# A change to a kernel

A Trainium2 kernel in raw Bass. Each change is traced through the code before it is run; then its result is given, and at the end why.

## The kernel

This version passes the check below. Parts that the changes do not touch are left out, as marked.

~~~python
import concourse.bass as bass
from concourse import mybir
from concourse.alu_op_type import AluOpType as ALU
from contextlib import ExitStack, contextmanager
F32 = mybir.dt.float32
I32 = mybir.dt.int32
BF16 = mybir.dt.bfloat16
ACT = mybir.ActivationFunctionType
X = mybir.AxisListType.X
P = 128
D = 256
KT = D // P
# ... lines 13 to 15 left out
NBASIS = 4
RBF = 64
FFN = 4 * D
U = 4
# ... lines 20 to 22 left out
S_LOC, S_W, S_IDX, S_WORDS = D + 1, D + 2, D + 3, D + 4
CB = 5
# ... lines 25 to 44 left out
                def sem(name):
                    taken.append(nc.alloc_semaphore(name=tag + name))
                    return taken[-1]
# ... lines 48 to 52 left out
    def link(instruction, signal=None, value=0):
        if signal is None:
            count[0] += 1
            signal, value = sem, count[0]
        instruction.then_inc(signal, 1)
        engine.wait_ge(signal, value)
# ... lines 59 to 62 left out
def pipelined(engine, total, ring, stages, between=None):
    ahead, behind = max(lead for lead, _ in stages), min(lead for lead, _ in stages)
    def known(k):
        for lead, step in stages:
            if 0 <= k + lead < total:
                step(Turn((k + lead) // ring, (k + lead) % ring, ring))
    for k in range(-ahead, ring):
        known(k)
    starts = [1, *sorted(between or ()), total // ring - 1]
    for begin, end in zip(starts, starts[1:]):
        if begin in (between or ()):
            between[begin]()
        with engine.Fori(begin, end) as i:
            for q in range(ring):
                for lead, step in stages:
                    step(Turn(i + (q + lead) // ring, (q + lead) % ring, ring))
    for k in range(total - ring, total - behind):
        known(k)
def wait(engine, sem, value):
    if not isinstance(value, int) or value > 0:
        engine.wait_ge(sem, value)
# ... lines 84 to 90 left out
        for one, ahead in ((add_one, lead), (other_one, other_lead)):
# ... lines 92 to 95 left out
def bc(ap, axis, n):
    shape = list(ap.shape)
    shape.insert(axis, n)
    return ap.unsqueeze(axis).broadcast_to(shape)
def sort_memory(s, g):
    EP, EC, NB, NT = g.EP, g.EC, g.NB, g.NT
    m = Graph()
    m.key, m.tmp_i = (s.sb(n, [EP, EC], I32) for n in ("key", "tmp_i"))
    m.blk_f, m.pos_f, m.part_f = (s.sb(n, [EP, EC]) for n in ("blk_f", "pos_f", "part_f"))
    m.mask = s.sb("mask", [EP, NB * EC], BF16)
    m.rank = s.sb("rank", [P, CB * max(EC, NT)])
    m.ends, m.count, m.before, m.shift = (s.sb(n, [EP, NB]) for n in ("ends", "count", "before", "shift"))
# ... lines 108 to 118 left out
def rank_edges(dve, link, g, m, loc_out, turn):
    EC, NB = g.EC, g.NB
    ti = m.tmp_i[:, :]
    link(dve.tensor_scalar(ti, m.key[:, :], P - 1, None, ALU.bitwise_and))
    link(dve.tensor_copy(loc_out, ti))
    link(dve.tensor_scalar(ti, m.key[:, :], 7, None, ALU.arith_shift_right))
    link(dve.tensor_copy(m.blk_f[:, :], ti))
    for c in range(0, NB, CB):
        mk, rk = m.mask[:, c * EC:(c + CB) * EC], m.rank[:, 0:CB * EC]
        rk3, mk3 = (x.rearrange("p (b j) -> p b j", b=CB) for x in (rk, mk))
        link(dve.tensor_tensor(mk3, bc(m.blk_f[:, :], 1, CB), bc(g.iota_t[:, c:c + CB], 2, EC), ALU.is_equal))
# ... lines 130 to 139 stand in the diff
def begin_blocks(dve, link, g, m, turn):
    dve.wait_ge(m.summed, turn)
    link(dve.tensor_scalar(m.tiles_i[:, :], m.sums[:, 1, :], float(P - 1), None, ALU.add))
    link(dve.tensor_scalar(m.tiles_i[:, :], m.tiles_i[:, :], 7, None, ALU.arith_shift_right))
# ... lines 144 to 147 left out
    link(dve.tensor_tensor(m.before[:, :], m.sums[:, 0, :], m.before[:, :], ALU.subtract))
    link(dve.scalar_tensor_tensor(out=m.shift[:, :], in0=m.first_t[:, :], scalar=float(P), in1=m.before[:, :],
                                  op0=ALU.mult, op1=ALU.add))
    link(dve.tensor_scalar(m.shift[:, :], m.shift[:, :], -1.0, None, ALU.add))
# ... lines 152 to 170 stand in the diff
    for c in range(0, NB, CB):
        link(dve.tensor_tensor(ge.rearrange("p (b t) -> p b t", b=CB), bc(g.iota_t[:, :], 1, CB),
                               bc(m.first_t[:, c:c + CB], 2, NT), ALU.is_ge))
        begun = m.begun if c == 0 else m.more
        link(dve.tensor_reduce(begun[:, :], ge.rearrange("p (b t) -> p t b", b=CB), X, ALU.add))
# ... lines 176 to 178 left out
def find_gaps(dve, link, g, m, gap_out):
    NB, NT = g.NB, g.NT
    gaps, inside, slot, other, ti = m.gaps, m.inside, m.slot, m.other, m.gap_i
    link(dve.scalar_tensor_tensor(out=gaps[:, :], in0=m.tiles_f[:, :], scalar=float(P), in1=m.sums[:, 1, :],
                                  op0=ALU.mult, op1=ALU.subtract))
    link(dve.tensor_scalar(inside[:, :], gaps[:, :], g.lane[:, 0:1], None, ALU.is_gt))
    link(dve.scalar_tensor_tensor(out=slot[:, :], in0=m.first_t[:, :], scalar=float(P), in1=m.sums[:, 1, :],
                                  op0=ALU.mult, op1=ALU.add))
# ... lines 187 to 198 left out
    link(dve.tensor_scalar(other[:, :], slot[:, :], float(NT * P), float(NT * P), ALU.is_ge, ALU.mult))
    link(dve.tensor_copy(ti[:, :], slot[:, :]))
    link(dve.tensor_scalar(ti[:, :], ti[:, :], P - 1, None, ALU.bitwise_and))
    link(dve.tensor_copy(gaps[:, :], ti[:, :]))
    link(dve.tensor_copy(ti[:, :], slot[:, :]))
    link(dve.tensor_scalar(ti[:, :], ti[:, :], 7, None, ALU.arith_shift_right))
# ... lines 205 to 223 stand in the diff
        m.gaps, m.inside, m.slot, m.other, m.over = (s.sb(n, [P, NB]) for n in ("gaps", "inside", "slot", "other", "over"))
        m.gap_i = s.sb("gap_i", [P, NB], I32)
        gap_row = s.sb("gap_row", [P, NB], I32)
        row_s = s.sb("row_s", [EP, EC], I32)
        side = s.sb("side", [EP, EC, 3])
        iota_i = s.sb("iota_i", [P, NT], I32)
        lane_i = s.sb("lane_i", [P, 1], I32)
        blank_d = s.sb("blank_d", [P, g.FILL_D * D_WORDS])
        blank_s = s.sb("blank_s", [P, S_WORDS])
# ... lines 233 to 241 left out
        rT = [s.sb(f"rT{q}", [RBF, U * P]) for q in range(few)]
        raw = [s.sb(f"raw{q}", [P, KT, U * P]) for q in range(few)]
        hid = [s.sb(f"hid{q}", [P, KT, U * P]) for q in range(few)]
        space = s.sb("space", [P, max(2 * NB * D, ring * U * S_WORDS)])
        nodes, made_h = (space[:, k * NB * D:(k + 1) * NB * D].rearrange("p (b f) -> p b f", f=D) for k in range(2))
        msg = [space[:, q * U * S_WORDS:(q + 1) * U * S_WORDS].rearrange("p (u w) -> p u w", u=U) for q in range(ring)]
# ... lines 248 to 269 stand in the diff
                x = g.inp["x"]
# ... lines 271 to 284 stand in the diff
                    sp.dma_start(g.rec_d[:, bass.ds(i * (g.FILL_D * D_WORDS), g.FILL_D * D_WORDS)],
                                 blank_d[:, :].bitcast(I32)).then_inc(filled, 16)
                fifth = NB // 5
                for c in range(0, NB, fifth):
                    sp.wait_ge(taken, c + fifth)
                    sp.dma_start(table[c * P:(c + fifth) * P, :].rearrange("(b p) f -> p b f", p=P),
                                 made_h[:, c:c + fifth, :]).then_inc(stored, 16)
                sp.wait_ge(split, 1)
# ... lines 293 to 305 stand in the diff
            def _(pool):
                link = chain(pool, pool_step)
                link(pool.iota(g.iota_t[:, :], pattern=[[1, NT]], base=0, channel_multiplier=0,
                               allow_small_or_imprecise_dtypes=True))
                link(pool.iota(g.lane[:, :], pattern=[[0, 1]], base=0, channel_multiplier=1,
                               allow_small_or_imprecise_dtypes=True))
                link(pool.memset(g.ident[:, :], 0.0))
                link(pool.affine_select(out=g.ident[:, :], in_=g.ident[:, :], compare_op=ALU.not_equal, fill=1.0,
                                        base=0, pattern=[[-1, P]], channel_multiplier=1))
# ... lines 315 to 353 stand in the diff
            @block.tensor
            def _(pe):
                pe.wait_ge(pool_step, 6)
                pe.wait_ge(x_in, 32)
                pe.wait_ge(zeroed, 1)
                pe.wait_ge(w_in, 64)
# ... lines 360 to 375 left out
                        turn_block(b + 1)
                    multiply(b)
                pe.wait_ge(taken, NB)
# ... lines 379 to 385 stand in the diff
                        step = pe.transpose(psR[:, u * P:(u + 1) * P], att[t.q % few][:, u, :], g.ident[:, :])
                    step.then_inc(turned, 1)
                def hide_product(t):
                    pe.wait_ge(copied, t.n + 1)
                    wait(pe, evacuated, t.n)
# ... lines 391 to 406 stand in the diff
                act.preload_act_table_set("natural_log_exp_and_others")
                def keep_block(b):
                    act.wait_ge(turned_x, b + 1)
# ... lines 410 to 422 left out
                def copy_radial(t):
                    act.wait_ge(turned, t.n + 1)
                    wait(act, hidden, t.n - (few - 1))
                    act.activation(rT[t.q % few][:, :], psR[:, :], ACT.Copy).then_inc(copied, 1)
                def note(t):
                    wait(act, sent[t.q], t.i * (16 * U))
# ... lines 429 to 435 stand in the diff
                    act.activation(o, o, ACT.Exp, scale=-1.0).then_inc(exped, 1)
                    act.wait_ge(exped, t.n + 1)
                    act.activation(o, o, ACT.Ln, scale=0.5, bias=half[:, 0:1]).then_inc(lned, 1)
                pipelined(act, groups, ring, [(2, copy_radial), (1, soften), (0, note)])
            @block.vector
            def _(dve):
                link = chain(dve, dve_step)
                link(dve.memset(m.key[:, :], NB * P))
                link(dve.memset(iota_i[:, :], NB * P))
                link(dve.memset(m.tmp_i[:, :], 0))
                link(dve.memset(m.part_f[:, :], 0.0), keyed, 1)
                link(dve.memset(nodes[:, whole:, :], 0.0), zeroed, 1)
                link(dve.memset(blank_s[:, :], 0.0))
# ... lines 449 to 457 left out
                dve.wait_ge(dst_in, 96)
                dve.wait_ge(keys_in, 32)
                dve.wait_ge(pool_step, 8)
# ... lines 461 to 492 left out
                def evacuate(t):
                    dve.wait_ge(hidden, t.n + 1)
                    wait(dve, hidded, t.n - (few - 1))
                    for k in range(KT):
                        step = dve.tensor_scalar(raw[t.q % few][:, k, :], psH[:, k, :], bf1[:, k:k + 1], None, ALU.add)
                    step.then_inc(evacuated, 1)
                def hide(t):
                    dve.wait_ge(evacuated, t.n + 1)
                    dve.wait_ge(lned, t.n + 1)
# ... lines 502 to 523 stand in the diff
    def __init__(self, g, first, last, then=None):
        self.g, self.first, self.last, self.then = g, first, last, then
    def load(self, sp, loaded):
        pass
    def make(self, pool, loaded, made):
# ... lines 529 to 532 left out
    def send(self, pool, placed):
        g = self.g
        for j in range(self.first, self.last):
            pool.indirect_dma_start(g.rec_d_rows, bass.IndirectOffsetOnAxis(ap=g.row_d[:, j:j + 1], axis=0),
                                    g.rec_all[:, j, :], None).then_inc(placed, 16)
        pool.wait_ge(placed, 16 * (self.last - self.first))
def sum_by_source(core, g, acc, placing):
    NT = g.NT
    groups, ring = NT // U, g.RING
    whole, rest = divmod(g.N, P)
    with core.phase() as s:
# ... lines 544 to 546 left out
        loaded = [s.sem(f"loaded{q}") for q in range(ring)]
        cleared, hotted, placed, x_in, zeroed = (s.sem(n) for n in ("cleared", "hotted", "placed", "x_in", "zeroed"))
        summed, added = ([s.sem(f"{n}{u}") for u in range(U)] for n in ("summed", "added"))
        with core.nc.Block() as block:
            @block.sync
            def _(sp):
                x = g.inp["x"]
                def load(t):
                    wait(sp, summed[U - 1], t.n - (ring - 1))
                    sp.dma_start(msg[t.q][:, :, :].rearrange("p t w -> p (t w)"),
                                 g.rec_s[:, bass.ds(t.n * (U * S_WORDS), U * S_WORDS)]).then_inc(loaded[t.q], 16)
# ... lines 558 to 560 left out
                sp.dma_start(g.x[0:rest, whole, :], x[whole * P:g.N, :]).then_inc(x_in, 16)
                sp.wait_ge(x_in, 32)
            @block.gpsimd
            def _(pool):
                placing.send(pool, placed)
            @block.tensor
            def _(pe):
# ... lines 568 to 575 left out
            def _(dve):
# ... lines 577 to 579 left out
                def hot_one(t, u):
                    if u == 0:
                        dve.wait_ge(loaded[t.q], t.i * 16 + 16)
# ... lines 583 to 599 left out
def fetch_edges(core, g):
    with core.phase() as s:
        back = s.sem("back")
        with core.nc.Block() as block:
            @block.sync
            def _(sp):
                sp.dma_start(g.edge_d[:, :, :].rearrange("p t w -> p (t w)"), g.rec_d).then_inc(back, 16)
                sp.wait_ge(back, 16)
def linear(core, g, ins, weights, bias=None, func=ACT.Identity, dst=None, tables=(), plus=(), held=None,
           norm=None, hidden=None, again=None,
           before=ACT.Copy, side=None):
    NB, ring = g.NB, g.LRING
# ... lines 612 to 626 left out
    with core.phase() as s:
# ... lines 628 to 640 left out
        w_in, staged, turned, kept = (s.sem(n) for n in ("w_in", "staged", "turned", "kept"))
# ... lines 642 to 651 left out
        measured, joined, rooted, inverted, centred, gained, finished, go, eps_set = (
# ... lines 653 to 656 left out
        shown, gelued, absed, exped, lned, half_set = (
            s.sem(n) for n in ("shown", "gelued", "absed", "exped", "lned", "half_set"))
# ... lines 659 to 667 left out
        with core.nc.Block() as block:
            @block.sync
            def _(sp):
                k0 = 0
                if held is None:
                    for k, pieces in zip(kts, weights):
                        c0 = 0
                        for piece in pieces:
                            sp.dma_start(w[:, k0:k0 + k, c0:c0 + piece.shape[1]],
                                         piece.rearrange("(k p) n -> p k n", p=P)).then_inc(w_in, 16)
                            c0 += piece.shape[1]
                        k0 += k
                for row, ap in zip(rows, norm or ()):
                    sp.dma_start(row[:, :], ap.partition_broadcast(P)).then_inc(w_in, 16)
                if hidden is not None:
                    sp.dma_start(hw[:, :, :], hidden[0].rearrange("(k p) n -> p k n", p=P)).then_inc(w_in, 16)
                    sp.dma_start(hb[:, :], hidden[1].rearrange("(k p) -> p k", p=P), allow_slow_non_contiguous=True)\
                        .then_inc(w_in, 16)
                if side is not None:
                    side.load(sp, side_in)
                if n_loads:
                    sp.wait_ge(w_in, 16 * n_loads)
                if tables:
                    def store(t):
                        sp.wait_ge(taken[-1], t.n + 1)
                        c0 = 0
                        for table in tables:
                            n = table.shape[1]
                            sp.dma_start(table[bass.ds(t.n * P, P), :], target(t, c0, c0 + n)).then_inc(stored[t.q], 16)
# ... lines 697 to 700 left out
            def take(act, t):
                if held_out is not None:
                    wait(act, stored[t.q], t.i * (16 * len(tables)))
                for c, (c0, c1) in enumerate(chunks):
                    act.wait_ge(made[c], t.n + 1)
                    if c and c0 >= biased:
                        act.sem_inc(go, 1)
                    act.activation(target(t, c0, c1), psO[t.q % RO][c][:, 0:c1 - c0], func).then_inc(taken[c], 1)
            @block.scalar
            def _(act):
                def put(t):
                    wait(act, turned, t.n - (ring - 1))
# ... lines 713 to 727 left out
                def soften(t):
                    act.wait_ge(made[0], t.n + 1)
                    wait(act, taken[0], t.n - (ring - 1))
                    act.activation(soft[t.q][:, :], psO[t.q % RO][0][:, 0:n_out], ACT.Abs).then_inc(absed, 1)
                    act.wait_ge(absed, t.n + 1)
                    act.activation(soft[t.q][:, :], soft[t.q][:, :], ACT.Exp, scale=-1.0).then_inc(exped, 1)
                    act.wait_ge(exped, t.n + 1)
                    act.activation(soft[t.q][:, :], soft[t.q][:, :], ACT.Ln, scale=0.5, bias=half[:, 0:1]).then_inc(lned, 1)
                stages = [(3, put)]
                if hidden is not None:
                    act.wait_ge(w_in, 16 * n_loads)
# ... lines 739 to 753 left out
            def _(pool):
                def gain_and_shift(t):
                    o = target(t, 0, D) if again is None else more[t.q][:, :]
                    pool.wait_ge(centred, t.n + 1)
                    pool.tensor_tensor(scaled[t.q][:, :], scaled[t.q][:, :], rows[0][:, :], ALU.mult).then_inc(gained, 1)
# ... lines 759 to 762 left out
                if norm:
                    pool.wait_ge(w_in, 16 * n_loads)
                    pipelined(pool, NB, ring, [(0, gain_and_shift)])
            @block.tensor
            def _(pe):
                if n_loads:
                    pe.wait_ge(w_in, 16 * n_loads)
                def turn(t):
# ... lines 771 to 775 left out
                    step.then_inc(turned, 1)
                def hide(t):
# ... lines 778 to 784 left out
                def multiply(t):
                    pe.wait_ge(kept if hidden is None else gelued, t.n + 1)
# ... lines 787 to 799 left out
            def _(dve):
# ... lines 801 to 865 left out
def norm_and_store(core, g, x, y):
    NB, ring = g.NB, g.LRING
    with core.phase() as s:
# ... lines 869 to 873 left out
        added, measured, joined, rooted, inverted, centred, go, eps_set = (
            s.sem(n) for n in ("added", "measured", "joined", "rooted", "inverted", "centred", "go", "eps_set"))
        stored = [s.sem(f"stored{q}") for q in range(ring)]
        with core.nc.Block() as block:
            @block.sync
            def _(sp):
# ... lines 880 to 887 left out
            def _(act):
# ... lines 889 to 894 left out
            def _(dve):
# ... lines 896 to 917 left out
def aggregate_pass(core, g, acc, table, idx, loc, blk, weight=None, factor=None, clear=True):
    groups, ring = g.NT // U, g.RING
    with core.phase() as s:
# ... lines 921 to 925 left out
        gathered = [s.sem(f"gathered{q}") for q in range(ring)]
        staged, hotted, cleared, turn = (s.sem(n) for n in ("staged", "hotted", "cleared", "turn"))
        summed, added = ([s.sem(f"{n}{u}") for u in range(U)] for n in ("summed", "added"))
        with core.nc.Block() as block:
            @block.scalar
            def _(act):
# ... lines 932 to 941 left out
            def _(pool):
                def fetch(t):
                    pool.wait_ge(staged, t.n + 1)
                    wait(pool, summed[U - 1], t.n - (ring - 1))
                    pool.sem_inc(turn, 1)
                    for u in range(U):
                        pool.indirect_dma_start(rows[t.q][:, u, :], None, table,
                                                bass.IndirectOffsetOnAxis(ap=at[t.q][:, u:u + 1], axis=0))\
                            .then_inc(gathered[t.q], 16)
                pipelined(pool, groups, ring, [(0, fetch)])
            @block.tensor
            def _(pe):
# ... lines 954 to 962 left out
            def _(dve):
# ... lines 964 to 994 left out
def score_pass(core, g, acc, q_table, k_table, score, type_hot, choose):
    groups, ring = g.NT // U, g.RING
    edge_f = g.edge_d[:, :, :].bitcast(F32)
    UH = U * H
    with core.phase() as s:
# ... lines 1000 to 1006 left out
        rest = s.sb("rest", [P, 2, UH])
# ... lines 1008 to 1017 left out
        gathered = [s.sem(f"gathered{q}") for q in range(ring)]
        staged, multiplied, reduced, scored, kept, parted, turned, copied, measured, hotted, masked, counted = (
# ... lines 1020 to 1023 left out
        cleared, turn, dve_step = s.sem("cleared"), s.sem("turn"), s.sem("dve_step")
        with core.nc.Block() as block:
            @block.scalar
            def _(act):
# ... lines 1028 to 1035 left out
                def mask(t):
# ... lines 1037 to 1055 left out
            def _(pool):
                def fetch(t):
                    pool.wait_ge(staged, t.n + 1)
                    wait(pool, reduced, t.n - (ring - 1))
                    pool.sem_inc(turn, 1)
                    for u in range(U):
                        for n, (rows, table) in enumerate(((kg, k_table), (qg, q_table))):
                            pool.indirect_dma_start(rows[t.q][:, u, :], None, table,
                                                    bass.IndirectOffsetOnAxis(ap=at[t.q][:, u, n:n + 1], axis=0))\
                                .then_inc(gathered[t.q], 16)
                pipelined(pool, groups, ring, [(0, fetch)])
            @block.tensor
            def _(pe):
# ... lines 1069 to 1092 left out
                def turn_split(t):
                    pe.wait_ge(parted, t.n + 1)
                    wait(pe, copied, t.n)
                    pe.transpose(psT[:, :], split[t.q][:, :, :].rearrange("p k n -> p (k n)"), g.ident4[:, 0:P])\
                        .then_inc(turned, 1)
                pipelined(pe, groups, ring, [(0, show_half(0)), (1, turn_split), (0, show_half(1)), (0, count)])
            @block.vector
            def _(dve):
# ... lines 1101 to 1111 left out
                def multiply(t):
                    dve.wait_ge(gathered[t.q], t.i * (2 * 16 * U) + 2 * 16 * U)
                    dve.tensor_tensor(kg[t.q][:, :, :], kg[t.q][:, :, :], qg[t.q][:, :, :], ALU.mult).then_inc(multiplied, 1)
# ... lines 1115 to 1119 left out
                def finish(t):
# ... lines 1121 to 1123 left out
                    dve.scalar_tensor_tensor(out=sc[t.q][:, :, :], in0=part[t.q][:, :, :], scalar=float(HD) ** -0.5,
                                             in1=bc(extra[t.q][:, :], 2, H), op0=ALU.mult, op1=ALU.add).then_inc(scored, 1)
                def divide(k):
                    def step(t):
                        all_of, parts = sc[t.q][:, :, :].rearrange("p u h -> p (u h)"), split[t.q]
                        dve.wait_ge(dividing[k - 1] if k else scored, t.n + 1)
                        if k == 0:
                            wait(dve, turned, t.n - (ring - 1))
                            dve.tensor_copy(parts[:, 0, :], all_of).then_inc(dividing[0], 1)
                        elif k == 1:
                            dve.tensor_tensor(rest[:, 0, :], all_of, parts[:, 0, :], ALU.subtract).then_inc(dividing[1], 1)
                        elif k == 2:
                            dve.tensor_copy(parts[:, 1, :], rest[:, 0, :]).then_inc(dividing[2], 1)
# ... lines 1137 to 1139 left out
                        else:
                            dve.tensor_copy(parts[:, 2, :], rest[:, 1, :]).then_inc(parted, 1)
                    return step
                def find(u):
                    def step(t):
                        dve.wait_ge(spread[u], t.n + 1)
                        wait(dve, topped[u], t.n)
                        dve.tensor_reduce(best[:, u, :], psM[u % 2][:, :, :], X, ALU.max).then_inc(found[u], 1)
# ... lines 1148 to 1169 left out
def value_pass(core, g, acc, v_table, score, type_hot):
    groups, ring = g.NT // U, g.RING
    edge_f = g.edge_d[:, :, :].bitcast(F32)
    with core.phase() as s:
# ... lines 1174 to 1182 left out
        gathered = [s.sem(f"gathered{q}") for q in range(ring)]
        place = [s.sb(f"place{q}", [P, U]) for q in range(ring)]
        staged, hotted, turned, copied, spread, lowered, picked, expd, weighed = (
            s.sem(n) for n in ("staged", "hotted", "turned", "copied", "spread", "lowered", "picked", "expd", "weighed"))
        summed, added = ([s.sem(f"{n}{u}") for u in range(U)] for n in ("summed", "added"))
        cleared, turn, dve_step = s.sem("cleared"), s.sem("turn"), s.sem("dve_step")
        with core.nc.Block() as block:
            @block.scalar
            def _(act):
                def stage(t):
                    wait(act, gathered[t.q], t.i * (16 * U))
# ... lines 1194 to 1197 left out
                def copy_hot(t):
                    act.wait_ge(turned, t.n + 1)
                    wait(act, spread, t.n - (ring - 1))
                    act.activation(hotT[t.q][:, :, :], psT[:, :, :], ACT.Copy).then_inc(copied, 1)
# ... lines 1202 to 1207 left out
            def _(pool):
                def fetch(t):
                    pool.wait_ge(staged, t.n + 1)
                    wait(pool, summed[U - 1], t.n - (ring - 1))
                    pool.sem_inc(turn, 1)
                    for u in range(U):
                        pool.indirect_dma_start(val[t.q][:, u, 0:D], None, v_table,
                                                bass.IndirectOffsetOnAxis(ap=at[t.q][:, u:u + 1], axis=0))\
                            .then_inc(gathered[t.q], 16)
                pipelined(pool, groups, ring, [(0, fetch)])
            @block.tensor
            def _(pe):
                pe.wait_ge(cleared, 1)
                def turn_hot(t):
                    pe.wait_ge(hotted, t.n + 1)
                    wait(pe, copied, t.n)
                    for u in range(U):
                        step = pe.transpose(psT[:, u, :], hot[t.q][:, u, :], g.ident[:, :])
                    step.then_inc(turned, 1)
                def expand(t):
                    pe.wait_ge(copied, t.n + 1)
# ... lines 1229 to 1242 left out
            def _(dve):
# ... lines 1244 to 1262 left out
                def weigh(t):
# ... lines 1264 to 1266 left out
                    dve.wait_ge(gathered[t.q], t.i * (16 * U) + 16 * U)
                    v = val[t.q][:, :, 0:D].rearrange("p u (h d) -> p u h d", h=H)
                    dve.tensor_tensor(v, v, bc(val[t.q][:, :, D:D + H], 3, HD), ALU.mult).then_inc(weighed, 1)
# ... lines 1270 to 1278 left out
def divide_heads(core, g, acc):
    with core.phase() as s:
        step = s.sem("step")
        with core.nc.Block() as block:
            @block.vector
            def _(dve):
# ... lines 1285 to 1289 left out
def degrees(core, g, acc):
    with core.phase() as s:
        step = s.sem("step")
        with core.nc.Block() as block:
            @block.vector
            def _(dve):
# ... lines 1296 to 1298 left out
class Relations:
    def __init__(self, basis, comp, root, base, c, term, made, which):
        self.basis, self.comp, self.root = basis, comp, root
        self.base, self.c, self.term, self.made, self.which = base, c, term, made, which
    def load(self, sp, loaded):
        for n in range(NBASIS):
            sp.dma_start(self.base[:, n * KT * D:(n + 1) * KT * D].rearrange("p (k n) -> p k n", k=KT),
                         self.basis[n].rearrange("(k p) n -> p k n", p=P)).then_inc(loaded, 16)
        sp.dma_start(self.c[:, :], self.comp.rearrange("r b -> (r b)").partition_broadcast(P)).then_inc(loaded, 16)
        sp.dma_start(self.made[:, :, R * D:], self.root.rearrange("(k p) n -> p k n", p=P)).then_inc(loaded, 16)
        sp.wait_ge(loaded, 16 * (NBASIS + 2))
    def make(self, pool, loaded, made):
        link = chain(pool, made)
        pool.wait_ge(loaded, 16 * (NBASIS + 2))
        for r in self.which:
            o = self.made[:, :, r * D:(r + 1) * D]
            for n in range(NBASIS):
                base = self.base[:, n * KT * D:(n + 1) * KT * D].rearrange("p (k n) -> p k n", k=KT)
# ... lines 1317 to 1326 left out
        link, g, UH = chain(pool, made), self.g, U * H
# ... lines 1328 to 1332 left out
def graph_layers(nc, inp, out):
    core, g = Core(nc), Graph()
    g.inp, g.out = inp, out
    g.N, g.E = inp["x"].shape[0], inp["src"].shape[0]
# ... lines 1337 to 1345 stand in the diff
    g.NT = -(-((g.E + g.NB * (P - 1)) // P) // body) * body
    g.LRING = max(n for n in range(1, 6) if g.NB % n == 0)
    g.FILL_D = g.NT // 8
    w = g.inp
    def scratch(name, shape, dt=F32):
        return nc.dram_tensor(name, shape, dt, kind="Internal").ap()
# ... lines 1352 to 1358 stand in the diff
    h_table, q_table, k_table, v_table = (scratch(n, (g.NPAD, D)) for n in ("h_table", "q_table", "k_table", "v_table"))
    tables = [scratch(f"table{n}", (g.NPAD, D)) for n in range(3)]
    rel_tables = [scratch(f"rel_table{n}", (g.NPAD, R * D)) for n in range(2)]
    layers = w["L2_gnn_W_agg"].shape[0]
# ... lines 1363 to 1372 left out
    with ExitStack() as stay:
# ... lines 1374 to 1377 left out
        g.iota = sb("iota", [P, P])
# ... lines 1379 to 1388 left out
        g.row_d = g.norm[:, 0:g.EC].bitcast(I32)
        with ExitStack() as early:
            def esb(name, shape, dt=F32):
                return early.enter_context(nc.sbuf_tensor(name, shape, dt))
            g.tri = esb("tri", [P, P])
# ... lines 1394 to 1400 stand in the diff
        sums = sb("sums", [P, g.NB, ROW])
        parts = [0, 200, 250, 310, g.EC]
        sum_by_source(core, g, sums, Placing(g, parts[0], parts[1]))
        degrees(core, g, sums)
        with nc.sbuf_tensor("m", [P, g.NB, D], F32) as m:
# ... lines 1406 to 1409 left out
        with nc.sbuf_tensor("score", [P, g.NT, H], F32) as score, \
                nc.sbuf_tensor("type_hot", [P, g.NT, R], BF16) as type_hot:
            with nc.sbuf_tensor("choose", [3 * U * H, U * H, P], BF16) as choose:
# ... lines 1413 to 1430 left out
        for n in range(layers):
            with nc.sbuf_tensor(f"base{n}", [P, NBASIS * KT * D], F32) as base:
# ... lines 1433 to 1462 left out
~~~

## The check

Each version is built for the chip and then run in the instruction-level simulator with its race detector on. The run must end, and the outputs must be finite and agree with the reference within bounds. A version can fail by a data race, a semaphore race, a deadlock, NaN or inf, wrong values, a read of memory that it has not written, or a refusal by the build. The simulator fills memory that was never written with NaN and refuses most reads of bytes that still belong to an earlier tile. The race detector takes semaphore waits and drains, with what follows from them, as order. Queue order serves between TensorE's matmuls and transposes, except in the row-tile case below; on another engine it does not order a compute instruction's write after an earlier compute instruction's read, whatever the distance. It also counts as data races, when nothing orders them, two engines on one PSUM bank and 32-partition quadrant, reads included; two matmuls from different row tiles of one tiling mode into one bank and quadrant; and two Pool instructions in which different Q7 cores both read or both write the same 16 partitions, the cores being counted from each operand's start partition. A wait on an engine's compute instruction covers its earlier compute instructions. Most reads of SBUF or PSUM bytes last written under another tensor's name are refused, padding included.

## Change 1, to the kernel above

~~~diff
--- before.py
+++ after.py
@@ -130,10 +130,11 @@
         link(dve.tensor_tensor_scan(rk, mk, mk, 0.0, ALU.add, ALU.max))
         link(dve.tensor_copy(m.ends[:, c:c + CB], rk3[:, :, EC - 1]))
         link(dve.tensor_tensor(rk, rk, mk, ALU.mult))
-        ranked = m.part_f if c else m.pos_f
-        link(dve.tensor_reduce(ranked[:, :], rk.rearrange("p (b j) -> p j b", b=CB), X, ALU.add))
-        if c:
-            link(dve.tensor_tensor(m.pos_f[:, :], m.pos_f[:, :], m.part_f[:, :], ALU.add))
+        for b in range(CB):
+            if c + b == 0:
+                link(dve.tensor_copy(m.pos_f[:, :], rk3[:, 0, :]))
+            else:
+                link(dve.tensor_tensor(m.pos_f[:, :], m.pos_f[:, :], rk3[:, b, :], ALU.add))
     ends, count = (x[:, :].rearrange("p (c b) -> p c b", b=CB) for x in (m.ends, m.count))
     link(dve.tensor_copy(count[:, :, 0], ends[:, :, 0]))
     link(dve.tensor_tensor(count[:, :, 1:CB], ends[:, :, 1:CB], ends[:, :, 0:CB - 1], ALU.subtract), m.counted, turn)
@@ -152,19 +153,16 @@
 def place_edges(dve, link, g, m, row_out):
     EC, NB, NT = g.EC, g.NB, g.NT
     ti = m.tmp_i[:, :]
-    for c in range(0, NB, CB):
-        mk, rk = m.mask[:, c * EC:(c + CB) * EC], m.rank[:, 0:CB * EC]
-        rk3, mk3 = (x.rearrange("p (b j) -> p b j", b=CB) for x in (rk, mk))
-        link(dve.tensor_tensor(rk3, mk3, bc(m.shift[:, c:c + CB], 2, EC), ALU.mult))
-        link(dve.tensor_reduce(m.part_f[:, :], rk.rearrange("p (b j) -> p j b", b=CB), X, ALU.add))
-        link(dve.tensor_tensor(m.pos_f[:, :], m.pos_f[:, :], m.part_f[:, :], ALU.add))
+    for b in range(NB):
+        link(dve.scalar_tensor_tensor(out=m.pos_f[:, :], in0=m.mask[:, b * EC:(b + 1) * EC], scalar=m.shift[:, b:b + 1],
+                                      in1=m.pos_f[:, :], op0=ALU.mult, op1=ALU.add))
     link(dve.tensor_copy(ti, m.pos_f[:, :]))
     link(dve.tensor_scalar(ti, ti, P - 1, None, ALU.bitwise_and))
     link(dve.tensor_copy(m.part_f[:, :], ti))
     link(dve.tensor_copy(ti, m.pos_f[:, :]))
     link(dve.tensor_scalar(ti, ti, 7, None, ALU.arith_shift_right))
-    link(dve.scalar_tensor_tensor(out=m.pos_f[:, :], in0=m.part_f[:, :], scalar=float(NT), in1=ti, op0=ALU.mult, op1=ALU.add))
-    link(dve.tensor_tensor(row_out, m.pos_f[:, :], g.beyond[:, :], ALU.add))
+    link(dve.scalar_tensor_tensor(out=row_out, in0=m.part_f[:, :], scalar=float(NT), in1=ti, op0=ALU.mult, op1=ALU.add))
+    link(dve.tensor_tensor(row_out[:, EC - 1:EC], row_out[:, EC - 1:EC], g.beyond[:, :], ALU.add))
 def find_blocks(dve, link, g, m, blk_out):
     NB, NT = g.NB, g.NT
     ge = m.rank[:, 0:CB * NT]
@@ -205,19 +203,18 @@
     link(dve.scalar_tensor_tensor(out=slot[:, :], in0=gaps[:, :], scalar=float(NT), in1=ti[:, :], op0=ALU.mult, op1=ALU.add))
     link(dve.tensor_tensor(gap_out, slot[:, :], other[:, :], ALU.add))
 def load_edges(sp, g, tile, ap, sem):
-    last, rest = g.EP - 1, g.EC - g.PADS
-    sp.dma_start(tile[0:last, :], ap[0:last * g.EC].rearrange("(p j) -> p j", p=last)).then_inc(sem, 16)
-    sp.dma_start(tile[last:g.EP, 0:rest], ap[last * g.EC:g.E].unsqueeze(0)).then_inc(sem, 16)
+    full = g.EC - 1
+    sp.dma_start(tile[:, 0:full], ap[0:P * full].rearrange("(p j) -> p j", p=P)).then_inc(sem, 16)
+    sp.dma_start(tile[0:g.REST, full:g.EC], ap[P * full:g.E].unsqueeze(1)).then_inc(sem, 16)
 def filter_in_order(core, g, table):
-    EP, EC, NB, NT, PADS = g.EP, g.EC, g.NB, g.NT, g.PADS
-    groups, ring, LAST, REST = EC // U, g.MRING, g.EP - 1, g.EC - g.PADS
+    EP, EC, NB, NT = g.EP, g.EC, g.NB, g.NT
+    groups, ring, full = EC // U, g.MRING, g.EC - 1
     few = 4
     whole, rest = divmod(g.N, P)
     n_rows = g.n_bias // D
     bf2 = g.bias_at["bf2"]
     attr = g.inp["edge_attr_64"]
-    body = attr[0:LAST * EC, :].rearrange("(p j) f -> p j f", p=LAST)
-    tail = g.attr_tail.rearrange("j f -> (j f)").unsqueeze(0)
+    body = attr[0:P * full, :].rearrange("(p j) f -> p j f", p=P)
     with core.phase() as s:
         m = sort_memory(s, g)
         m.more = s.sb("more", [P, NT])
@@ -248,22 +245,24 @@
         psR = s.ps("psR", [RBF, U * P])
         psH = s.ps("psH", [P, KT, U * P])
         psW = s.ps("psW", [P, U, D])
-        keyed, keys_in, dst_in, dve_step, pool_step, blanked, filled, tail_in = (
-            s.sem(n) for n in ("keyed", "keys_in", "dst_in", "dve_step", "pool_step", "blanked", "filled", "tail_in"))
+        keyed, keys_in, dst_in, dve_step, pool_step, blanked, filled = (
+            s.sem(n) for n in ("keyed", "keys_in", "dst_in", "dve_step", "pool_step", "blanked", "filled"))
         w_in, x_in, zeroed, bias_in, split, moved, back, stored = (
             s.sem(n) for n in ("w_in", "x_in", "zeroed", "bias_in", "split", "moved", "back", "stored"))
         turned_x, kept, made, taken = (s.sem(n) for n in ("turned_x", "kept", "made", "taken"))
         aimed, placed, gapped, closed, cleared = (s.sem(n) for n in ("aimed", "placed", "gapped", "closed", "cleared"))
         loaded = [s.sem(f"loaded{q}") for q in range(few)]
-        gathered, sent = ([s.sem(f"{n}{q}") for q in range(ring)] for n in ("gathered", "sent"))
-        turned, copied, hidden, evacuated, absed, exped, lned, hidded, filtered, msged, noted, go = (
-            s.sem(n) for n in ("turned", "copied", "hidden", "evacuated", "absed", "exped", "lned", "hidded",
-                               "filtered", "msged", "noted", "go"))
+        gathered = [[s.sem(f"gathered{q}_{pair}") for pair in range(2)] for q in range(ring)]
+        sent = [s.sem(f"sent{q}") for q in range(ring)]
+        filtered, msged = ([s.sem(f"{n}{pair}") for pair in range(2)] for n in ("filtered", "msged"))
+        turned, copied, hidden, evacuated, absed, exped, lned, hidded, noted, go = (
+            s.sem(n) for n in ("turned", "copied", "hidden", "evacuated", "absed", "exped", "lned", "hidded", "noted", "go"))
         with core.nc.Block() as block:
             @block.sync
             def _(sp):
                 sp.wait_ge(keyed, 1)
                 load_edges(sp, g, m.key, g.inp["src"], keys_in)
+                sp.dma_start(w[:, :, :], g.inp["L0_gnn_W_in2f"].rearrange("(k p) n -> p k n", p=P)).then_inc(w_in, 16)
                 load_edges(sp, g, iota_i[:, 0:EC], g.inp["dst"], dst_in)
                 load_edges(sp, g, m.tmp_i, g.inp["edge_type_8"], dst_in)
                 load_edges(sp, g, m.part_f, g.inp["edge_weight1"].rearrange("e o -> (e o)"), dst_in)
@@ -271,14 +270,11 @@
                 sp.dma_start(nodes[:, 0:whole, :], x[0:whole * P, :].rearrange("(b p) f -> p b f", p=P)).then_inc(x_in, 16)
                 sp.wait_ge(zeroed, 1)
                 sp.dma_start(nodes[0:rest, whole, :], x[whole * P:g.N, :]).then_inc(x_in, 16)
-                sp.dma_start(w[:, :, :], g.inp["L0_gnn_W_in2f"].rearrange("(k p) n -> p k n", p=P)).then_inc(w_in, 16)
                 sp.dma_start(wf1[:, :], g.inp["L0_gnn_Wf1"]).then_inc(w_in, 16)
                 sp.dma_start(bf1[:, :], g.inp["L0_gnn_bf1"].rearrange("(k p) -> p k", p=P),
                              allow_slow_non_contiguous=True).then_inc(w_in, 16)
                 sp.dma_start(wf2[:, :, :], g.inp["L0_gnn_Wf2"].rearrange("(k p) n -> p k n", p=P)).then_inc(w_in, 16)
                 sp.wait_ge(blanked, 1)
-                sp.dma_start(g.attr_tail[0:REST, :], attr[LAST * EC:g.E, :]).then_inc(tail_in, 16)
-                sp.dma_start(g.attr_tail[REST:EC, :], blank_s[0:PADS, 0:RBF]).then_inc(tail_in, 16)
                 for n, ap in g.biases.items():
                     sp.dma_start(bias[g.bias_at[n] // D:g.bias_at[n] // D + 1, :], ap.unsqueeze(0)).then_inc(bias_in, 16)
                 with sp.Fori(0, NT // g.FILL_D) as i:
@@ -293,13 +289,14 @@
                 sp.dma_start(g.bias_parts.rearrange("k (p c) -> p k c", p=n_rows), parts[:, :, :]).then_inc(moved, 16)
                 sp.wait_ge(moved, 16)
                 sp.dma_start(g.bias3[:, :], g.bias_parts).then_inc(back, 16)
-                sp.wait_ge(tail_in, 32)
                 def load(t):
                     wait(sp, turned, t.n - (few - 1))
                     a = att[t.q % few]
-                    sp.dma_start(a[0:LAST, :, :], body[:, bass.ds(t.n * U, U), :]).then_inc(loaded[t.q % few], 16)
-                    sp.dma_start(a[LAST:EP, :, :].rearrange("p u f -> p (u f)"), tail[:, bass.ds(t.n * (U * RBF), U * RBF)])\
-                        .then_inc(loaded[t.q % few], 16)
+                    if isinstance(t.n, int) and t.n == groups - 1:
+                        sp.dma_start(a[:, 0:U - 1, :], body[:, t.n * U:full, :]).then_inc(loaded[t.q % few], 16)
+                        sp.dma_start(a[0:g.REST, U - 1, :], attr[P * full:g.E, :]).then_inc(loaded[t.q % few], 16)
+                    else:
+                        sp.dma_start(a[:, :, :], body[:, bass.ds(t.n * U, U), :]).then_inc(loaded[t.q % few], 16)
                 pipelined(sp, groups, ring, [(0, load)])
                 sp.wait_ge(filled, 16 * (NT // g.FILL_D))
             @block.gpsimd
@@ -315,39 +312,41 @@
                 link(pool.memset(g.ones[:, :], 1.0))
                 link(pool.affine_select(out=g.tri[:, :], in_=g.ones[:, :], compare_op=ALU.is_gt, fill=0.0,
                                         base=0, pattern=[[1, P]], channel_multiplier=-1))
-                link(pool.iota(g.beyond[:, :], pattern=[[1, EC]], base=P * NT + 8 * NT - g.E, channel_multiplier=EC,
+                link(pool.iota(g.beyond[:, :], pattern=[[0, 1]], base=P * NT + 8 * NT, channel_multiplier=1,
                                allow_small_or_imprecise_dtypes=True))
                 link(pool.affine_select(out=g.beyond[:, :], in_=g.beyond[:, :], compare_op=ALU.is_ge, fill=0.0,
-                                        base=-g.E, pattern=[[1, EC]], channel_multiplier=EC))
+                                        base=-g.REST, pattern=[[0, 1]], channel_multiplier=1))
                 pool.wait_ge(aimed, 1)
                 pool.wait_ge(stored, 80)
-                def fetch(n):
+                def fetch(n, pair):
                     q, i = n % ring, n // ring
                     if i:
                         pool.wait_ge(sent[q], i * (16 * U))
-                    for u in range(U):
+                    for u in (2 * pair, 2 * pair + 1):
                         pool.indirect_dma_start(msg[q][:, u, 0:D], None, table,
                                                 bass.IndirectOffsetOnAxis(ap=g.at_d[:, n * U + u:n * U + u + 1], axis=0))\
-                            .then_inc(gathered[q], 16)
-                def send(n):
+                            .then_inc(gathered[q][pair], 16)
+                def send(n, pair):
                     q = n % ring
-                    pool.wait_ge(msged, n + 1)
-                    for u in range(U):
+                    pool.wait_ge(msged[pair], n + 1)
+                    for u in (2 * pair, 2 * pair + 1):
                         pool.indirect_dma_start(g.rec_s_rows,
                                                 bass.IndirectOffsetOnAxis(ap=row_s[:, n * U + u:n * U + u + 1], axis=0),
                                                 msg[q][:, u, :], None).then_inc(sent[q], 16)
                 ahead = ring - 1
                 for n in range(ahead):
-                    fetch(n)
+                    fetch(n, 0)
+                    fetch(n, 1)
                 pool.wait_ge(gapped, 1)
                 for b in range(NB):
                     pool.indirect_dma_start(g.rec_s_rows, bass.IndirectOffsetOnAxis(ap=gap_row[:, b:b + 1], axis=0),
                                             blank_s[:, :], None).then_inc(closed, 16)
                 pool.wait_ge(placed, 1)
                 for n in range(groups):
-                    send(n)
-                    if n + ahead < groups:
-                        fetch(n + ahead)
+                    for pair in range(2):
+                        send(n, pair)
+                        if n + ahead < groups:
+                            fetch(n + ahead, pair)
                 pool.wait_ge(closed, 16 * NB)
                 for q in range(ring):
                     pool.wait_ge(sent[q], 16 * U * (groups // ring))
@@ -379,7 +378,8 @@
                 sum_counts(pe, g, m, 1)
                 pe.wait_ge(back, 16)
                 def turn_radial(t):
-                    pe.wait_ge(loaded[t.q % few], (t.i * (ring // few) + t.q // few) * 32 + 32)
+                    last = isinstance(t.n, int) and t.n == groups - 1
+                    pe.wait_ge(loaded[t.q % few], (t.i * (ring // few) + t.q // few) * 16 + (32 if last else 16))
                     wait(pe, copied, t.n)
                     pe.sem_inc(go, 1)
                     for u in range(U):
@@ -391,16 +391,18 @@
                     for k in range(KT):
                         step = pe.matmul(psH[:, k, :], wf1[:, k * P:(k + 1) * P], rT[t.q % few][:, :], start=True, stop=True)
                     step.then_inc(hidden, 1)
-                def filter_product(t):
-                    pe.wait_ge(hidded, t.n + 1)
-                    wait(pe, msged, t.n)
-                    for u in range(U):
+                def filter_pair(t, pair):
+                    if pair == 0:
+                        pe.wait_ge(hidded, t.n + 1)
+                    wait(pe, msged[pair], t.n)
+                    for u in (2 * pair, 2 * pair + 1):
                         pe.matmul(psW[:, u, :], g.ones3[:, :], g.bias3[:, bf2:bf2 + D], start=True, stop=False)
                         for k in range(KT):
                             step = pe.matmul(psW[:, u, :], hid[t.q % few][:, k, u * P:(u + 1) * P], wf2[:, k, :],
                                              start=False, stop=(k == KT - 1))
-                    step.then_inc(filtered, 1)
-                pipelined(pe, groups, ring, [(2, turn_radial), (1, hide_product), (0, filter_product)],
+                    step.then_inc(filtered[pair], 1)
+                pipelined(pe, groups, ring, [(2, turn_radial), (0, lambda t: filter_pair(t, 0)), (1, hide_product),
+                                              (0, lambda t: filter_pair(t, 1))],
                           {g.PAUSES[1]: lambda: sum_counts(pe, g, m, 2)})
             @block.scalar
             def _(act):
@@ -429,7 +431,7 @@
                     act.activation(msg[t.q][:, :, S_LOC:S_IDX + 1], side[:, bass.ds(t.n * U, U), :], ACT.Copy).then_inc(noted, 1)
                 def soften(t):
                     act.wait_ge(evacuated, t.n + 1)
-                    wait(act, filtered, t.n - (few - 1))
+                    wait(act, filtered[1], t.n - (few - 1))
                     o = hid[t.q % few][:, :, :]
                     act.activation(o, raw[t.q % few][:, :, :], ACT.Abs).then_inc(absed, 1)
                     act.wait_ge(absed, t.n + 1)
@@ -502,22 +504,24 @@
                     o = hid[t.q % few][:, :, :]
                     dve.scalar_tensor_tensor(out=o, in0=raw[t.q % few][:, :, :], scalar=0.0, in1=o,
                                              op0=ALU.max, op1=ALU.add).then_inc(hidded, 1)
-                def messages(t):
-                    dve.wait_ge(gathered[t.q], t.i * (16 * U) + 16 * U)
-                    dve.wait_ge(filtered, t.n + 1)
-                    dve.wait_ge(noted, t.n + 1)
-                    for u in range(U):
+                def message_pair(t, pair):
+                    dve.wait_ge(gathered[t.q][pair], t.i * 32 + 32)
+                    dve.wait_ge(filtered[pair], t.n + 1)
+                    if pair == 0:
+                        dve.wait_ge(noted, t.n + 1)
+                    for u in (2 * pair, 2 * pair + 1):
                         step = dve.scalar_tensor_tensor(out=msg[t.q][:, u, 0:D], in0=psW[:, u, :],
                                                         scalar=msg[t.q][:, u, S_W:S_W + 1], in1=msg[t.q][:, u, 0:D],
                                                         op0=ALU.mult, op1=ALU.mult)
-                    step.then_inc(msged, 1)
+                    step.then_inc(msged[pair], 1)
                 def rank_by_target():
                     link(dve.tensor_copy(m.key[:, :], g.rec_all[:, :, D_DST]))
                     rank_edges(dve, link, g, m, g.rec_all[:, :, D_LOC].bitcast(F32), 2)
                 def place_by_target():
                     begin_blocks(dve, link, g, m, 2)
                     place_edges(dve, link, g, m, g.row_d)
-                pipelined(dve, groups, ring, [(1, evacuate), (0, messages), (1, hide)],
+                pipelined(dve, groups, ring, [(0, lambda t: message_pair(t, 0)), (1, evacuate),
+                                               (0, lambda t: message_pair(t, 1)), (1, hide)],
                           {g.PAUSES[0]: rank_by_target, g.PAUSES[2]: place_by_target,
                            g.PAUSES[3]: lambda: find_blocks(dve, link, g, m, g.blk_d[:, :])})
 class Placing:
@@ -1337,9 +1341,9 @@
     g.NB = -(-g.N // P)
     g.NPAD = g.NB * P
     g.EP, g.MRING = P, 8
-    g.EC = -(-g.E // (P * U * g.MRING)) * U * g.MRING
-    g.PADS = g.EP * g.EC - g.E
-    assert g.PADS < min(P, g.EC) and g.NB % CB == 0
+    g.EC = g.E // P + 1
+    g.REST = g.E - P * (g.EC - 1)
+    assert g.REST > 0 and g.EC % (U * g.MRING) == 0 and g.NB % CB == 0
     g.PAUSES = (4, 6, 8, 10)
     g.RING = 5
     body = g.RING * U
@@ -1352,7 +1356,6 @@
     past = 8 * g.NT + P
     rec_d = scratch("rec_d", (P * g.NT + past, D_WORDS), I32)
     rec_s = scratch("rec_s", (P * g.NT + past, S_WORDS))
-    g.attr_tail = scratch("attr_tail", (g.EC, RBF))
     g.rec_d_rows, g.rec_s_rows = rec_d, rec_s
     g.rec_d = rec_d[0:P * g.NT, :].rearrange("(p t) w -> p (t w)", p=P)
     g.rec_s = rec_s[0:P * g.NT, :].rearrange("(p t) w -> p (t w)", p=P)
@@ -1394,7 +1397,7 @@
             g.ones = esb("ones", [P, P])
             g.iota_t = esb("iota_t", [P, g.NT])
             g.lane = esb("lane", [P, 1])
-            g.beyond = esb("beyond", [P, g.EC])
+            g.beyond = esb("beyond", [P, 1])
             g.at_d = esb("at_d", [P, g.EC], I32)
             filter_in_order(core, g, h_table)
         g.x = sb("nodes", [P, g.NB, D])
~~~

### Trace

1. Hunks in order.
   - `rank_edges`: the reduce over blocks becomes adds into `pos_f`.
   - `place_edges`: per-block `scalar_tensor_tensor` on `mask`, `shift`, `pos_f`; `row_out` is written directly, then its last column gets `beyond`.
   - `load_edges`: new edge layout, 2 DMAs per call as before.
   - `filter_in_order`: names, `body`, `attr_tail` and `tail_in` gone; `gathered[q][pair]`, `filtered[pair]`, `msged[pair]`.
   - sync: `w` load moved up; `load` issues one DMA per group, two for the last.
   - Pool: `beyond` becomes [P, 1]; fetch and send by pair.
   - PE: the `loaded` count, and `filter_pair` before and after `hide_product`.
   - ACT: `soften` waits `filtered[1]`.
   - DVE: `message_pair`, with pair 0 now before `evacuate`.
   - `graph_layers`: `EC`, `REST`, assert, `attr_tail` and the `beyond` shape.

2. `rank_edges`. At c=0, b=0 `pos_f` is copied from `rk3[:, 0, :]`; for c=0, b=1..4 and each later c it adds one block. The sum over blocks equals the former reduces, on whole numbers in fp32. Each op goes through `link`, which waits for its own increment. No printed wait of another engine names `dve_step`, so the changed number of links moves no printed threshold.

3. `place_edges`. An edge matches one block, so `mask*shift + pos_f` summed over NB blocks gives the old value. `in0` is bf16 SBUF, the scalar is an fp32 [P,1], and `in1` and `out` coincide exactly; both inputs start at partition 0. `row_out` as int32 holds p*NT + t, far below 2^24 and so exact. Pads match no block and stay at 0 before `beyond`.

4. Layout. The old assert gives `PADS` < 128 with EC a multiple of 32, and `parts` needs EC above 310. Taking EC = 320 as the example, full = 319 and REST = E - 128*319. Pads are column 319, partitions REST..127. `beyond` is P*NT + 8*NT + p where p - REST >= 0, else 0. Its maximum is P*NT + 8*NT + 127, and the table has P*NT + 8*NT + 128 rows: in bounds and unique. The Pool links are still 8, so `pool_step, 8` holds. The key, dst, type and weight tiles are all filled whole by memset first, and the `keyed` link follows those memsets, so the pads are written bytes.

5. Attribute loads with 80 groups, ring 8, few 4. Group 0 waits 16 and group 4 waits 32. Group 79 takes slot 3 and waits 19*16 + 32 = 336; the increments are 19*16 + 32 = 336. Is group 79 always a Python int? The Fori runs i = 1..8; with lead 0 it reaches 71, with lead 2 it reaches 73. Group 79 comes from the static tail in both engines. `body[:, 316:319]` has 3 columns. The pad rows of `a[:, 3, :]` still hold group 75's attributes: finite and written. The reuse of that slot is guarded by `turned` >= 76. This closes.

6. Moved `w` load: `w_in` still totals 64 and PE waits 64. `dst_in` 96 and `keys_in` 32 still match three and one calls of two DMAs.

7. Pool pairs. `fetch(n + 7, 0)` after `send(n, 0)` uses slot (n-1)%8 and waits `sent[q]` for i*64, covering both pairs of group n-1, already issued. `gathered[q][pair]` gains 32 per round, matched by `t.i * 32 + 32`. `send(n, 1)` waits `msged[1]`, which comes after DVE's `noted` wait in pair 0. No fault here.

8. PSUM. `psW` is [P, 4, 256] fp32, 4 KiB. `psH`, just before it, needs bank alignment because each `psH[:, k, :]` matmul fills 512 fp32; the Trainium skill's page on PSUM limits one matmul output to one 2 KiB bank. With consecutive placement u = 0,1 is one bank and u = 2,3 the next, so PE on one pair and DVE on the other touch different banks. The same bank is held by `msged[pair]` >= n. `hid` reuse waits `filtered[1]` >= n-3, the last PE read of group n-4. Closed.

9. Progress of the first trips, since the DVE stage order moved. The DVE list is now `[(0, message 0), (1, evacuate), (0, message 1), (1, hide)]`.
   - k = -1: `evacuate(0)`, `hide(0)`.
   - k = 0: `message_pair(0, 0)`, `evacuate(1)`, `message_pair(0, 1)`, `hide(1)`.

   PE at k = -2 does `turn_radial(0)`; at k = -1 `turn_radial(1)` and `hide_product(0)`; at k = 0 `turn_radial(2)`, `filter_pair(0, 0)`, `hide_product(1)`. `filter_pair(0, 0)` waits `hidded` >= 1, from `hide(0)`: met. `hide_product(1)` waits `copied` >= 2 and `evacuated` >= 1: met. So `filtered[0]` and `hidden` advance.

10. What else does `message_pair(0, 0)` need? It has `if pair == 0: dve.wait_ge(noted, t.n + 1)`, so `noted` >= 1. The only printed increment is ACT's `.then_inc(noted, 1)` in `note`. The ACT order is unchanged: `pipelined(act, groups, ring, [(2, copy_radial), (1, soften), (0, note)])`.
   - k = -2: `copy_radial(0)`.
   - k = -1: `copy_radial(1)`, `soften(0)`, which needs `evacuated` >= 1, met.
   - k = 0: `copy_radial(2)`, then `soften(1)`, then `note(0)`.

   `soften(1)` begins with `act.wait_ge(evacuated, t.n + 1)`, that is `evacuated` >= 2. The second increment comes from `evacuate(1)`, which sits on DVE behind `message_pair(0, 0)`.

11. Can anything break this ring? DVE is at `noted` >= 1 with `noted` = 0; ACT is at `evacuated` >= 2 with `evacuated` = 1. Each sequencer takes its waits in program order, so `note(0)` cannot pass `soften(1)`, nor `evacuate(1)` pass `message_pair(0, 0)`. Before the change `evacuate(1)` stood ahead of `messages(0)`, which fed `soften(1)` and then `note(0)`. No left-out line lies between these stages in the printed stage lists. The cycle does not depend on DMA timing.

12. Consequence for the rest. PE stops after a few groups, `filter_pair(1, 0)` lacking `hidded` >= 2. Pool stops at `send(0, 0)` on `msged[0]` >= 1, if its earlier waits are met. The layout, counts, banks and rows closed in steps 2 to 8, so no earlier race or bad read is found. The forecast is a hang in the first group of the filter pipeline on every schedule, with ACT and DVE waiting on each other through `evacuated` and `noted`.

Verdict before the run: it deadlocks (chance of passing: 3 in 100).

### Result

The version deadlocked.

~~~text
DeadlockException: Deadlock detected!
simulate(): machine quiescent with 18 timeline(s) still parked — deadlock:
  core 0 I-31618: parked on SemWait { wait: SyncWait { sync_type: semaphore, id: 158, ant_name: Some("p1_turned"), wait_mode: sem_ge_reg, wait_value: None, wait_reg: Some("SP_tmp_126") }, receive_overhead_ns: 0 }
  core 0 I-3464: parked on SemWait { wait: SyncWait { sync_type: semaphore, id: 165, ant_name: Some("p1_hidded"), wait_mode: sem_ge_imm, wait_value: Some(2), wait_reg: None }, receive_overhead_ns: 12 }
  core 0 I-415: parked on SemWait { wait: SyncWait { sync_type: semaphore, id: 156, ant_name: Some("p1_msged0"), wait_mode: sem_ge_imm, wait_value: Some(1), wait_reg: None }, receive_overhead_ns: 8 }
  core 0 I-4486: parked on SemWait { wait: SyncWait { sync_type: semaphore, id: 161, ant_name: Some("p1_evacuated"), wait_mode: sem_ge_imm, wait_value: Some(2), wait_reg: None }, receive_overhead_ns: 8 }
[cut]
~~~

## Trying a fix

Steps 10 and 11 found it: `p1_evacuated` at 2 is the wait in ACT's `soften(1)`, `p1_hidded` at 2 PE's `filter_pair(1, 0)`, `p1_msged0` at 1 Pool's `send(0, 0)`. DVE's `noted` wait falls in the cut part. Moving `note` ahead of `soften` breaks the ring.

~~~diff
--- before.py
+++ after.py
@@ -439,5 +439,5 @@
                     act.wait_ge(exped, t.n + 1)
                     act.activation(o, o, ACT.Ln, scale=0.5, bias=half[:, 0:1]).then_inc(lned, 1)
-                pipelined(act, groups, ring, [(2, copy_radial), (1, soften), (0, note)])
+                pipelined(act, groups, ring, [(2, copy_radial), (0, note), (1, soften)])
             @block.vector
             def _(dve):
~~~

`note(n)` now needs only `sent` of group n-8, so `message_pair(n, 0)` gets `noted`, `evacuate(n+1)` follows and `soften(n+1)` runs. The risk is `note` writing `msg` over `made_h` too early; yet `note(1)` still follows `soften(1)`, hence `evacuate(1)`, `message_pair(0, 0)` and Pool's `stored` wait. Each later `note` keeps that order. Left-out lines and a fault hidden behind the hang, in the edge layout or the pairs, are what remains. Chance of passing: 85 in 100.

The patched version passed the check.

The run confirms that the swap ends the hang and that no second fault showed; it was not run on a chip. The patch cures the fault and keeps the pairs. It gives up one freedom: `soften(n + 1)` now stands behind the `sent` wait of `note(n)`. "needs only `sent`" is too narrow: `note(n)` also queues behind `copy_radial(n + 2)` and `soften(n)`. Putting `evacuate` first on DVE would also break the ring, but takes back part of the change.

## Why change 1 failed

The rule comes from the code: each engine's queue takes its waits in program order, so a stage list is an order of waits as well. Before the change `evacuate(1)` ran ahead of `messages(0)`, so `soften(1)` and then `note(0)` could finish. A chip would hang as well: the Trainium skill's hang page names unsatisfiable semaphore waits as a cause. Not run on a chip.

The trace in hindsight. The forecast of a hang was right. Steps 10 and 11 decided it and hold, and the message bears out step 12's waits on PE and Pool. EC = 320 in steps 4 and 5 is an example value, since the size is not printed, and it is a poor one: `g.PAUSES = (4, 6, 8, 10)` with `total // ring - 1` as the last loop end needs at least 12 rings of groups, so EC of at least 384, and the figures of 80 groups and group 79 in step 5 do not fit the kernel. The same matching of counts holds for any EC that the new assert admits, and the verdict does not use it. The doubts closed on layout, banks and counts (steps 2 to 8) gain support from the patched version, which keeps all those lines and passed.

To carry over. When a stage of a software pipeline is split or moved ahead of another on one engine, follow each of its waits to the signalling stage and check that the signalling engine's stage order does not first need something the moved stage now precedes. Run the prologue trips by hand on every queue involved, up to the first trip in which every stage takes part; here the ring closed at k = 0.
